# A change to a kernel

A Trainium2 kernel in raw Bass. Each change is traced through the code before it is run; then its result is given, and at the end why.

## The inputs

From the reference program:

~~~python
kernel_name = 'mk_xattn_seq_d1_seqx_r4_ef9d15'
~~~

The reference program's inputs, by name, type and shape:

~~~text
x: float32 [4, 512, 512]
ctx_2048: float32 [4, 64, 512]
L0_xattn_ln1_scale: float32 [512]
L0_xattn_ln1_offset: float32 [512]
L0_xattn_wq1: float32 [512, 2048]
L0_xattn_bq1: float32 [2048]
L0_xattn_wk1: float32 [512, 2048]
L0_xattn_bk1: float32 [2048]
L0_xattn_wv1: float32 [512, 2048]
L0_xattn_bv1: float32 [2048]
L0_xattn_wo1: float32 [2048, 512]
L0_xattn_bo1: float32 [512]
L0_xattn_bias_k1: float32 [1, 1, 16, 128]
L0_xattn_bias_v1: float32 [1, 1, 16, 128]
L0_xattn_ln2_scale: float32 [512]
L0_xattn_ln2_offset: float32 [512]
L0_xattn_wq2: float32 [512, 2048]
L0_xattn_bq2: float32 [2048]
L0_xattn_wk2: float32 [512, 2048]
L0_xattn_bk2: float32 [2048]
L0_xattn_wv2: float32 [512, 2048]
L0_xattn_bv2: float32 [2048]
L0_xattn_wo2: float32 [2048, 512]
L0_xattn_bo2: float32 [512]
L0_xattn_bias_k2: float32 [1, 1, 16, 128]
L0_xattn_bias_v2: float32 [1, 1, 16, 128]
L0_xattn_ln_mlp_scale: float32 [512]
L0_xattn_ln_mlp_offset: float32 [512]
L0_xattn_w_fc1: float32 [512, 2048]
L0_xattn_b_fc1: float32 [2048]
L0_xattn_w_fc2: float32 [2048, 512]
L0_xattn_b_fc2: float32 [512]
~~~

## The kernel

This version passes the check below. Parts that the changes do not touch are left out, as marked.

~~~python
import concourse.bass as bass
from concourse import mybir
from contextlib import ExitStack
F32 = mybir.dt.float32
F16 = mybir.dt.float16
U32 = mybir.dt.uint32
ALU = mybir.AluOpType
ACT = mybir.ActivationFunctionType
AX = mybir.AxisListType
RMAX = bass.bass_isa.ReduceOp.max
P = 128
B, Q, S, D, H, K, F = 4, 512, 64, 512, 16, 128, 2048
LAYERS = 2
C = D // P
TPB = Q // P
T = B * TPB
HS = H * S
BS = B * S
J = H // 2
G = 2
GH = H // G
FC = F // P
BLK = 512
EPS = 1e-5
QK_SCALE = float(K) ** -0.5
TOP = 2.0 ** 14
XTOP = 2.0 ** 11
LN_MAX = 23.0
EXP_MASK = 0x7F800000
WPARTS = 4
WB = FC // WPARTS
MLP_AHEAD = 3
W1_AT, W1_OUT = 8, 6
W2_AT, W2_OUT = 2, 0
VW_BANKS = 6
V_BQ, V_BK, V_BV, V_BIASK, V_BIASV, V_LNS = 0, H, 2 * H, 3 * H, 4 * H, 5 * H
# ... lines 37 to 43 left out
def program(nc, x_d, ctx_d, w_d, vec_d, rows_d, w12_d, y_d):
    with ExitStack() as ctx:
        def sb(name, shape, dt=F32):
            return ctx.enter_context(nc.sbuf_tensor(name, shape, dt))
        def sem(name):
            return ctx.enter_context(nc.semaphore(name))
# ... lines 50 to 57 left out
        hT = sb("hT", [P, 2, 2 * C, P], F16)
        xh = sb("xh", [P, D])
        xs = sb("xs", [P, 2, D], F16)
        crow = sb("crow", [P, D])
        vec = sb("vec", [P, V_ALL])
        kvb = sb("kvb", [P, LAYERS, 2, H])
        bq = sb("bq", [P, H])
        ones = sb("ones", [P, 1])
        neg_half = sb("neg_half", [P, 1])
        stats = sb("stats", [P, 6])
# ... lines 68 to 73 stand in the diff
        tot = sb("tot", [P, 2, H])
        mx = sb("mx", [P, 2, H])
        mw = sb("mw", [P, FC])
        lm = sb("lm", [P, 24])
        gm = sb("gm", [P, 24])
        msc = sb("msc", [P, G, C])
        up = sb("up", [P, 8])
# ... lines 81 to 85 left out
        UP_M, UP_VW, UP_H, UP_W1, UP_W2, UP_G = 0, 2, 3, 4, 5, 6
        def gm_layer(l):
            return 8 + 8 * l
        m16 = mreg[:].rearrange("p h n -> p (h n)").bitcast(F16).rearrange(
            "p (h b c a s) -> p h b c a s", h=H, b=B, c=C, a=2)
        mblk = mreg[:].rearrange("p h (u n) -> p (h u) n", u=2)
        mblk16 = mreg[:].rearrange("p h n -> p (h n)").bitcast(F16).rearrange("p (k a n) -> p k a n", a=2, n=BLK)
        v16 = vreg[:].rearrange("p b j n -> p (b j n)").bitcast(F16).rearrange(
            "p (b j a n) -> p b j a n", b=B, j=J, a=2)
        vblk = vreg[:].rearrange("p b j n -> p (b j) n")
        vblk16 = vreg[:].rearrange("p b j n -> p (b j n)").bitcast(F16).rearrange("p (k a n) -> p k a n", a=2, n=BLK)
        cT = ls[:, 0].rearrange("p (c s) -> p c s", c=C)
        look = ls[:, 1].rearrange("p (s n) -> p s n", s=2)
        ctemp = ph[:].rearrange("p a n -> p (a n)").bitcast(F32).rearrange("p (s n) -> p s n", s=2)
        orow = qk_bias[:, 0, GH * S:]
        qk_flat = qk_bias[:].rearrange("p b n -> p (b n)")
# ... lines 102 to 107 stand in the diff
            return mreg[:, h, 0:BLK]
        def wqv_at(h):
# ... lines 110 to 114 left out
        def mlp_rows_at(b):
            flat = vblk16[:, 0:4] if b == 0 else mblk16[:, W2_AT + FC + 4 * (b - 1):W2_AT + FC + 4 * b]
            return flat.rearrange("p k a n -> p (k a n)").rearrange("p (q e t) -> p q e t", q=TPB, e=2 * C)
        pairs = [ctx.enter_context(nc.psum_tensor(f"pair{s}", [P, 2 * BLK], F32)) for s in range(2)]
        kvp = [ctx.enter_context(nc.psum_tensor(f"kvp{s}", [P, BLK], F32)) for s in range(2)]
        acc = [ctx.enter_context(nc.psum_tensor(f"acc{s}", [P, BLK], F32)) for s in range(2)]
# ... lines 121 to 124 left out
        s_row = sem("s_row")
        s_mrow = sem("s_mrow")
        s_x = [sem(f"s_x{b}") for b in range(B)]
        s_wk = [sem(f"s_wk{j}") for j in range(J)]
        s_wq = [sem(f"s_wq{j}") for j in range(J)]
        s_wv = [sem(f"s_wv{j}") for j in range(J)]
        s_wo = [sem(f"s_wo{j}") for j in range(J)]
        s_w1 = [sem(f"s_w1_{k}") for k in range(WPARTS)]
        s_w2 = [sem(f"s_w2_{k}") for k in range(WPARTS)]
        s_look = [sem(f"s_look{k}") for k in range(2)]
        s_hT = [sem(f"s_hT{k}") for k in range(2)]
        s_hm = [sem(f"s_hm{b}") for b in range(B)]
# ... lines 137 to 148 left out
        s_lookmag = sem("s_lookmag")
# ... lines 150 to 154 left out
        s_mhi = sem("s_mhi")
        s_mlo = sem("s_mlo")
# ... lines 157 to 159 left out
        s_crow = sem("s_crow")
# ... lines 161 to 164 left out
        s_bn = sem("s_bn")
        s_mv = sem("s_mv")
# ... lines 167 to 174 stand in the diff
        s_ls = sem("s_ls")
        s_top = sem("s_top")
# ... lines 177 to 185 left out
        s_plo = sem("s_plo")
        s_pv = sem("s_pv")
        s_xc = sem("s_xc")
        s_xr = sem("s_xr")
        s_mlpsc = sem("s_mlpsc")
        s_whi = sem("s_whi")
        s_wlo = sem("s_wlo")
# ... lines 193 to 197 left out
        s_fc2 = sem("s_fc2")
        s_y = sem("s_y")
# ... lines 200 to 217 stand in the diff
        def _(sp):
            x_v = x_d.rearrange("(i p) d -> p i d", p=P)
# ... lines 220 to 222 left out
            def load_wk(l, j):
                sp.dma_start(mreg[:, 2 * j:2 * j + 2, 0:BLK], w_src(l, WK, j)).then_inc(s_wk[j], 16)
# ... lines 225 to 231 stand in the diff
            def load_x(b):
# ... lines 233 to 248 stand in the diff
                    sp.wait_ge(s_pv, n - 1)
                sp.dma_start_transpose(pt_hi[:, n % 2], ph[:, 0]).then_inc(s_pthi[n % 2], 16)
            def turn_lo(n):
                sp.wait_ge(s_plo, n + 1)
                if n >= 1:
                    sp.wait_ge(s_pv, n)
                sp.dma_start_transpose(pt_lo[:], ph[:, 1]).then_inc(s_ptlo, 16)
# ... lines 256 to 264 left out
            load_wq(0, J - 1)
            sp.wait_ge(s_acc0, 1)
            sp.dma_start(crow[0:1, :], rows_d[R_BO:R_BO + 1, :]).then_inc(s_row, 16)
            load_x(0)
            for j in range(J):
# ... lines 270 to 287 stand in the diff
                        turn_rows(base + i + 2)
                    if last:
                        if i == 6:
# ... lines 291 to 311 stand in the diff
                            sp.wait_ge(s_ls, 2 * (base + 2 * TPB))
                            load_orow(l + 1)
                        if i >= 8:
                            load_wk(l + 1, i - 8)
                        if i >= 9:
                            sp.wait_ge(s_pv, base + 2 * TPB)
                            load_wq(l + 1, i - 9)
                if not last:
# ... lines 320 to 323 left out
                    sp.dma_start(crow[0:1, :], rows_d[R_BO + l + 1:R_BO + l + 2, :]).then_inc(s_row, 16)
                    sp.wait_ge(s_pv, base + T)
                    for j in range(J):
                        load_wo(l + 1, j)
# ... lines 328 to 342 stand in the diff
                    sp.dma_start(y_v[:, i, :], x[:, i, :]).then_inc(s_out, 16)
            sp.wait_ge(s_out, 16 * T)
        @block.gpsimd
        def _(pool):
# ... lines 347 to 349 left out
            def all_max(count, at, cols):
                pool.wait_ge(s_lm, count)
                g.partition_all_reduce(gm[:, at:at + cols], lm[:, at:at + cols], P, RMAX).then_inc(s_gm, 1)
            def rstd_of(n):
                pool.wait_ge(s_mv, n + 1)
                g.tensor_scalar(ve[:], mv[:, 1:2], EPS, XTOP ** -2, ALU.add, ALU.mult).then_inc(s_ve, 1)
                pool.wait_ge(s_ve, n + 1)
                pool.wait_ge(s_const, 1)
                g.tensor_tensor(rstd[:], ve[:], neg_half[:], ALU.pow).then_inc(s_rstd, 1)
# ... lines 359 to 377 stand in the diff
                g.tensor_tensor(v, v, tot[:, n % 2, :].unsqueeze(2).to_broadcast([P, H, S]), ALU.mult).then_inc(s_prob, 1)
            def crow_part(l, h):
                pool.wait_ge(s_wo[h // 2], 16 * (l + 1))
                o = l * V_LAYER + V_BIASV + h
                g.tensor_scalar(ctemp[:, h % 2], wo_at(h), vec[:, o:o + 1], 1.0, ALU.mult, ALU.mult).then_inc(s_ctemp, 1)
                pool.wait_ge(s_ctemp, H * l + h + 1)
                if h:
                    pool.wait_ge(s_csum, H * l + h)
# ... lines 386 to 397 stand in the diff
                    pool.wait_ge(s_xc, base)
                g.memset(crow[:], 0.0).then_inc(s_acc0, 1)
# ... lines 400 to 402 left out
                all_max(3 + 3 * l, gm_layer(l) + 2, 2)
                if l:
# ... lines 405 to 419 stand in the diff
                normalise(base)
                rows_lo(base + 3)
                rstd_of(base + 4)
                normalise(base + 1)
# ... lines 424 to 477 stand in the diff
            def kv_evict(l, phase, j):
                u = pair_no(l, phase, j)
                act.wait_ge(s_kvmm, u + 1)
                for hh in range(2):
                    h = 2 * j + hh
                    dst = v_at(h) if phase else k_at(h)
                    last = a.activation(dst, kvp[j % 2][:, hh * BS:(hh + 1) * BS], ACT.Identity,
                                        bias=kvb[:, l, phase, h:h + 1])
                last.then_inc(s_kv, 1)
            def m_head(l, h):
                n = H * l + h
                act.wait_ge(s_qkbmm, n + 1)
                if h == GH:
                    act.wait_ge(s_bq, H * (l + 1))
                a.activation(qk_bias[:, :, h * S:(h + 1) * S], acc[h % 2][:, 0:BS].rearrange("p (b s) -> p b s", b=B),
                             ACT.Copy, scale=QK_SCALE).then_inc(s_qkb, 1)
# ... lines 494 to 518 stand in the diff
                    act.wait_ge(s_vwmm, k + 1 if b == 0 else B * (J * l + j + 1))
                    a.activation(v16[:, b, j, 0], vw_bank[(B * j + b) % VW_BANKS], ACT.Copy,
                                 scale=up[:, UP_VW:UP_VW + 1]).then_inc(s_vhi, 1)
# ... lines 522 to 527 left out
            def probs_hi(n):
                act.wait_ge(s_prob, n + 1)
                if n:
                    act.wait_ge(s_pthi[(n - 1) % 2], 16 * ((n - 1) // 2 + 1))
                a.activation(ph[:, 0], ls[:, n % 2], ACT.Copy, scale=TOP).then_inc(s_phi, 1)
            for l in range(LAYERS):
# ... lines 534 to 536 left out
                for j in range(J):
# ... lines 538 to 570 stand in the diff
                for i in range(2, T):
                    probs_hi(base + i - 1)
                    exps(base + i)
# ... lines 574 to 598 stand in the diff
            chained = [0]
            mags = [0]
            def link(instruction):
                chained[0] += 1
                instruction.then_inc(s_dve, 1)
                dve.wait_ge(s_dve, chained[0])
# ... lines 605 to 631 left out
            def m_scale(l, grp):
                at = gm_layer(l) + 2 * grp
                dve.wait_ge(s_gm, 2 + 3 * l + grp)
                link(v.tensor_scalar(bound[:, 0:1], gm[:, at:at + 1], gm[:, at + 1:at + 2], bound[:, 1 + l:2 + l],
                                     ALU.mult, ALU.mult))
                power(bound[:, 0:1], UP_M + grp)
                o = l * V_LAYER + V_LNS
                v.tensor_scalar(msc[:, grp], vec[:, o:o + C], up[:, UP_M + grp:UP_M + grp + 1], None,
                                ALU.mult).then_inc(s_msc, 1)
                dve.wait_ge(s_msc, G * l + grp + 1)
                link(v.tensor_scalar(dn_l[:, grp:grp + 1], dn[:, UP_M + grp:UP_M + grp + 1], QK_SCALE / XTOP, None,
# ... lines 643 to 655 stand in the diff
                                apply_absolute_value=True).then_inc(s_lookmag, 1)
            def row_stats(n):
                if n < T:
                    dve.wait_ge(s_x[n // TPB], 16)
                else:
                    dve.wait_ge(s_xr, n - T + 1)
                v.bn_stats(stats[:], x[:, n % T, :]).then_inc(s_bn, 1)
                dve.wait_ge(s_bn, n + 1)
                v.bn_aggr(mv[:], stats[:]).then_inc(s_mv, 1)
            def norm_rows(n):
                dve.wait_ge(s_rstd, n + 1)
                if n:
# ... lines 668 to 673 stand in the diff
                    dve.wait_ge(s_vhi, k + 1)
                    v.scalar_tensor_tensor(v16[:, b, j, 1], vw_bank[(B * j + b) % VW_BANKS], up[:, UP_VW:UP_VW + 1],
                                           v16[:, b, j, 0], ALU.mult, ALU.subtract).then_inc(s_vlo, 1)
            def tile_top(n):
                slot = n % 2
                b = n % T // TPB
                for grp in range(G):
                    at = slice(grp * BLK, (grp + 1) * BLK)
# ... lines 682 to 704 left out
            def probs_lo(n):
                dve.wait_ge(s_phi, n + 1)
                if n:
                    dve.wait_ge(s_ptlo, 16 * n)
                v.scalar_tensor_tensor(ph[:, 1], ls[:, n % 2], TOP, ph[:, 0], ALU.mult,
                                       ALU.subtract).then_inc(s_plo, 1)
            def tile_out(n):
                dve.wait_ge(s_pv, n + 1)
                dve.wait_ge(s_xc, n + 1)
                v.scalar_tensor_tensor(x[:, n % T, :], acc[n % 2][:], dn_vw[:, 0:1], x[:, n % T, :],
                                       ALU.mult, ALU.add).then_inc(s_xr, 1)
            def w_lo(k):
                landed, src, dst, col = w_block(k)
                dve.wait_ge(s_whi, k + 1)
                v.scalar_tensor_tensor(dst[:, 1], src, up[:, col:col + 1], dst[:, 0], ALU.mult,
                                       ALU.subtract).then_inc(s_wlo, 1)
# ... lines 721 to 734 left out
            for l in range(LAYERS):
                base = T * l
                last_layer = l == LAYERS - 1
                for j in range(J):
# ... lines 739 to 745 left out
                    if l and j == 3:
# ... lines 747 to 774 stand in the diff
                dve.wait_ge(s_lookmag, FC * (l + 1))
                at = gm_layer(l) + 4
                v.tensor_reduce(lm[:, at:at + 1], mx[:, 0, 0:J], AX.X, ALU.max)
                v.tensor_reduce(lm[:, at + 1:at + 2], mx[:, 1], AX.X, ALU.max)
# ... lines 779 to 794 stand in the diff
                row_stats(base + 4)
                vw_lo(l, 3)
                tile_sums(base + 1)
# ... lines 798 to 803 stand in the diff
                        norm_rows(base + i + 2)
# ... lines 805 to 828 stand in the diff
                        power(gm[:, gm_layer(l) + 6:gm_layer(l) + 7], col)
                        if last_layer:
                            link(v.tensor_tensor(dn_f[:, 1:2], dn[:, UP_W2:UP_W2 + 1], dn[:, UP_G:UP_G + 1], ALU.mult))
                        else:
                            at = gm_layer(l) + 6
                            link(v.tensor_scalar(bound[:, 4:5], gm[:, at:at + 1], bound[:, 3:4], float(D),
                                                 ALU.mult, ALU.mult))
# ... lines 836 to 868 stand in the diff
        def _(pe):
# ... lines 870 to 882 left out
            def m_head(l, h):
# ... lines 884 to 888 left out
                elif l:
# ... lines 890 to 901 stand in the diff
            def vw_pair(l, j):
                pe.wait_ge(s_wo[j], 16 * (l + 1))
                pe.wait_ge(s_kv, pair_no(l, 1, j) + 1)
                for b in range(B):
# ... lines 906 to 914 left out
                    for par in range(2):
                        last = t_.matmul(vw_bank[k % VW_BANKS][par * S:(par + 1) * S, :],
                                         v_at(2 * j + par)[:, b * S:(b + 1) * S], wo_at(2 * j + par),
                                         start=True, stop=True)
                    last.then_inc(s_vwmm, 1)
            def logits(n):
                l, i = divmod(n, T)
                b = i // TPB
# ... lines 923 to 929 stand in the diff
                    pe.wait_ge(s_ls, 2 * (n - 1))
                for grp in range(G):
                    for c in range(C):
                        for half, mhalf in ((0, 0), (0, 1), (1, 0)):
                            last = t_.matmul(pairs[slot][:, grp * BLK:(grp + 1) * BLK], hT[:, slot, half * C + c, :],
# ... lines 935 to 937 left out
            def attend(n):
# ... lines 939 to 947 left out
                for half, vhalves in ((0, (0, 1)), (1, (0,))):
                    if half:
                        pe.wait_ge(s_ptlo, 16 * (n + 1))
                    for j in range(J):
                        for vhalf in vhalves:
                            last = t_.matmul(acc[slot][:], pt_lo[:, j, :] if half else pt_hi[:, slot, j, :],
                                             v16[:, b, j, vhalf], start=(j == 0 and half + vhalf == 0),
                                             stop=(j == J - 1 and half == 1))
                last.then_inc(s_pv, 1)
            def fc1(b, f):
# ... lines 958 to 964 stand in the diff
                for c in range(C):
                    for whalf, half in ((0, 0), (0, 1), (1, 0)):
                        last = t_.matmul(kvp[f % 2][:], w[:, whalf, c * P:(c + 1) * P], rows[:, :, half * C + c, :],
                                         start=(c == 0 and whalf + half == 0), stop=(c == C - 1 and whalf == 1))
                last.then_inc(s_fc1, 1)
# ... lines 970 to 978 stand in the diff
                        pe.wait_ge(s_y, TPB * (b - 1) + q + 1)
                    for half, whalf in ((0, 0), (0, 1), (1, 0)):
                        last = t_.matmul(pairs[q // 2][:, (q % 2) * BLK:(q % 2 + 1) * BLK],
                                         gh[:, f % 2, half, q * P:(q + 1) * P], w[:, whalf],
                                         start=(f == 0 and half + whalf == 0), stop=(f == FC - 1 and half == 1))
                    if f == FC - 1 and q < TPB - 1:
                        last.then_inc(s_fc2t, 1)
                last.then_inc(s_fc2, 1)
            pe.wait_ge(s_const, 1)
            for l in range(LAYERS):
# ... lines 989 to 1003 left out
                pe.wait_ge(s_vlo, B * J * l + 27)
                t_.matmul(acc[0][:], ones[:, 0:1].to_broadcast([P, P]), crow[:], start=True, stop=True).then_inc(s_crowmm, 1)
                for i in range(2, T):
                    logits(base + i)
                    attend(base + i - 2)
# ... lines 1009 to 1025 stand in the diff
    from concourse.bass_utils import run_bass_kernel_spmd
    w = {k.replace("L0_xattn_", ""): np.asarray(v) for k, v in inputs.items()}
# ... lines 1028 to 1056 left out
~~~

## The check

Each version is built for the chip and then run in the instruction-level simulator with its race detector on. The run must end, and the outputs must be finite and agree with the reference within bounds. A version can fail by a data race, a semaphore race, a deadlock, NaN or inf, wrong values, a read of memory that it has not written, or a refusal by the build. The simulator fills memory that was never written with NaN and refuses most reads of bytes that still belong to an earlier tile.

## Change 1, to the kernel above

~~~diff
--- before.py
+++ after.py
@@ -68,6 +68,10 @@
         mv = sb("mv", [P, 2])
         ve = sb("ve", [P, 1])
         rstd = sb("rstd", [P, 1])
+        stats_m = sb("stats_m", [P, 6])
+        mv_m = sb("mv_m", [P, 2])
+        ve_m = sb("ve_m", [P, 1])
+        rstd_m = sb("rstd_m", [P, 1])
         top = sb("top", [P, 2, H])
         ntop = sb("ntop", [P, 2, H])
         etop = sb("etop", [P, 2, H])
@@ -102,6 +106,10 @@
         g32 = qk_flat[:, 0:2 * Q].rearrange("p (s n) -> p s n", s=2)
         gh = qk_flat[:, 2 * Q:4 * Q].bitcast(F16).rearrange("p (s a n) -> p s a n", s=2, a=2)
         srow_m, orow_m = vblk[:, 4], vblk[:, 5]
+        def xh_m(m):
+            return vblk[:, 6] if m < TPB else xh[:]
+        def xs_m(m):
+            return vblk16[:, 7] if m < TPB else xs[:]
         def k_at(h):
             return mreg[:, h, BLK:BLK + BS]
         def wk_at(h):
@@ -167,8 +175,16 @@
         s_ve = sem("s_ve")
         s_rstd = sem("s_rstd")
         s_xh = sem("s_xh")
-        s_xm = sem("s_xm")
-        s_xa = sem("s_xa")
+        s_mbn = sem("s_mbn")
+        s_mmv = sem("s_mmv")
+        s_mve = sem("s_mve")
+        s_mrstd = sem("s_mrstd")
+        s_mxh = sem("s_mxh")
+        s_mxm = sem("s_mxm")
+        s_mxa = sem("s_mxa")
+        s_mxhi = sem("s_mxhi")
+        s_mxlo = sem("s_mxlo")
+        s_mxc = sem("s_mxc")
         s_xhi = sem("s_xhi")
         s_xlo = sem("s_xlo")
         s_L = sem("s_L")
@@ -200,18 +216,21 @@
         block = ctx.enter_context(nc.Block())
         def pair_no(l, phase, j):
             return 2 * J * l + J * phase + j
-        MLP0 = T * LAYERS
+        ATT = T * LAYERS
         def turned(eng, n):
-            if n < MLP0:
-                eng.wait_ge(s_hT[n % 2], 16 * (n // 2 + 1))
-            else:
-                b, q = divmod(n - MLP0, TPB)
-                eng.wait_ge(s_hm[b], 16 * (q + 1))
+            eng.wait_ge(s_hT[n % 2], 16 * (n // 2 + 1))
+        def turned_m(eng, m):
+            eng.wait_ge(s_hm[m // TPB], 16 * (m % TPB + 1))
+        def w1_no(f):
+            return f if f < MLP_AHEAD else 2 * f - MLP_AHEAD + 1
+        def w2_no(f):
+            return MLP_AHEAD + 2 * f if f <= FC - MLP_AHEAD else FC + f
+        w_order = sorted([(w1_no(f), 0, f) for f in range(FC)] + [(w2_no(f), 1, f) for f in range(FC)])
         def w_block(k):
-            f = k // 2
-            if k % 2 == 0:
-                return s_w1[f // WB], vblk[:, W1_AT + f], vblk16[:, W1_OUT + f], UP_W1
-            return s_w2[f // WB], mblk[:, W2_AT + f], mblk16[:, W2_OUT + f], UP_W2
+            _, second, f = w_order[k]
+            if second:
+                return s_w2[f // WB], mblk[:, W2_AT + f], mblk16[:, W2_OUT + f], UP_W2
+            return s_w1[f // WB], vblk[:, W1_AT + f], vblk16[:, W1_OUT + f], UP_W1
         def late_blocks(f):
             return range(2 * (f + MLP_AHEAD), min(2 * (f + MLP_AHEAD + 1), 2 * FC))
         @block.sync
@@ -225,7 +244,7 @@
             def load_wq(l, j):
                 sp.dma_start(vreg[:, 0:2, j, :], w_src(l, WQ, j)).then_inc(s_wq[j], 16)
             def load_wv(l, j):
-                sp.wait_ge(s_mlo, H * l + 2 * j + 2)
+                sp.wait_ge(s_mlo, C * (H * l + 2 * j + 2))
                 sp.dma_start(vreg[:, 0:2, j, :], w_src(l, WV, j)).then_inc(s_wv[j], 16)
             def load_wo(l, j):
                 sp.dma_start(vreg[:, 2:4, j, :], w_src(l, WO, j)).then_inc(s_wo[j], 16)
@@ -233,16 +252,20 @@
                 sp.dma_start(x[:, b * TPB:(b + 1) * TPB, :], x_v[:, b * TPB:(b + 1) * TPB, :]).then_inc(s_x[b], 16)
             def load_orow(l):
                 sp.dma_start(orow, rows_d[R_LNO + l:R_LNO + l + 1, :].to_broadcast([P, D])).then_inc(s_orow, 16)
+            def load_look(l, n):
+                if FC * l + n >= 2:
+                    sp.wait_ge(s_lookmag, FC * l + n - 1)
+                at = (l * FC + n) * BLK
+                sp.dma_start(look[:, n % 2], w12_d[:, at:at + BLK]).then_inc(s_look[n % 2], 16)
             def turn_rows(n):
                 sp.wait_ge(s_xlo, n + 1)
-                src = xs[:].rearrange("p a d -> p (a d)")
-                if n < MLP0:
-                    if n >= 2:
-                        sp.wait_ge(s_L, 2 * (n - 1))
-                    sp.dma_start_transpose(hT[:, n % 2], src).then_inc(s_hT[n % 2], 16)
-                else:
-                    b, q = divmod(n - MLP0, TPB)
-                    sp.dma_start_transpose(mlp_rows_at(b)[:, q], src).then_inc(s_hm[b], 16)
+                if n >= 2:
+                    sp.wait_ge(s_L, 2 * (n - 1))
+                sp.dma_start_transpose(hT[:, n % 2], xs[:].rearrange("p a d -> p (a d)")).then_inc(s_hT[n % 2], 16)
+            def turn_mlp(m):
+                sp.wait_ge(s_mxlo, m + 1)
+                b, q = divmod(m, TPB)
+                sp.dma_start_transpose(mlp_rows_at(b)[:, q], xs_m(m).rearrange("p a d -> p (a d)")).then_inc(s_hm[b], 16)
             def turn_hi(n):
                 sp.wait_ge(s_phi, n + 1)
                 if n >= 2:
@@ -270,18 +293,26 @@
                 load_wo(0, j)
             for l in range(LAYERS):
                 base = T * l
+                load_look(l, 0)
+                load_look(l, 1)
                 for j in range(J):
                     load_wv(l, j)
-                if l == 0:
-                    for b in range(1, B):
-                        load_x(b)
+                    load_look(l, j + 2)
+                for n in range(J + 2, FC):
+                    load_look(l, n)
                 turn_rows(base)
                 turn_rows(base + 1)
+                if l == 0:
+                    load_x(1)
                 turn_rows(base + 2)
+                if l == 0:
+                    load_x(2)
                 last = l == LAYERS - 1
                 for i in range(1, T):
                     turn_hi(base + i - 1)
                     turn_lo(base + i - 1)
+                    if l == 0 and i == 1:
+                        load_x(3)
                     if not last and i == T - 1:
                         sp.dma_start(cT, ctx_d.rearrange("p (c s) -> p c s", c=C)).then_inc(s_ctx, 16)
                     if i + 2 < T:
@@ -291,21 +322,17 @@
                             sp.wait_ge(s_pv, base + TPB)
                             sp.dma_start(srow_m, rows_d[R_MLP_S:R_MLP_S + 1, :].to_broadcast([P, D])).then_inc(s_mrow, 16)
                             sp.dma_start(orow_m, rows_d[R_MLP_O:R_MLP_O + 1, :].to_broadcast([P, D])).then_inc(s_mrow, 16)
+                        if i >= 8 and i % 2 == 0:
+                            turn_mlp((i - 8) // 2)
                         for n in range(WPARTS):
-                            if i == 10 + n:
+                            if i == 10 + n + n // 2:
                                 sp.wait_ge(s_pv, base + 2 * TPB + TPB * (n // 2))
                                 at = W1_AT + n * WB
                                 sp.dma_start(vblk[:, at:at + WB, :].rearrange("p k n -> p (k n)"),
                                              w12_d[:, n * WB * BLK:(n + 1) * WB * BLK]).then_inc(s_w1[n], 16)
-                        if i == 13:
-                            turn_rows(MLP0)
-                        if i == 14:
-                            turn_rows(MLP0 + 1)
-                            turn_rows(MLP0 + 2)
-                            sp.wait_ge(s_xc, MLP0)
+                        if i == 15:
+                            sp.wait_ge(s_xc, ATT)
                             sp.dma_start(crow[:], rows_d[R_BFC2:R_BFC2 + 1, :].to_broadcast([P, D])).then_inc(s_row, 16)
-                        if i == 15:
-                            turn_rows(MLP0 + 3)
                     else:
                         if i == 8:
                             sp.wait_ge(s_L, 2 * (base + 2 * TPB))
@@ -328,15 +355,16 @@
                 else:
                     sp.wait_ge(s_L, 2 * (base + T))
                     for n in range(WPARTS):
+                        if n == 1:
+                            turn_hi(base + T - 1)
+                            turn_lo(base + T - 1)
                         at = W2_AT + n * WB
                         src = w12_d[:, FC * BLK + n * WB * BLK:FC * BLK + (n + 1) * WB * BLK]
                         sp.dma_start(mblk[:, at:at + WB, :].rearrange("p k n -> p (k n)"), src).then_inc(s_w2[n], 16)
-                    turn_hi(base + T - 1)
-                    turn_lo(base + T - 1)
             for b in range(B):
                 if b + 1 < B:
                     for q in range(TPB):
-                        turn_rows(MLP0 + TPB * (b + 1) + q)
+                        turn_mlp(TPB * (b + 1) + q)
                 for q in range(TPB):
                     i = TPB * b + q
                     sp.wait_ge(s_y, i + 1)
@@ -359,19 +387,28 @@
             def rows_lo(n):
                 pool.wait_ge(s_xhi, n + 1)
                 g.tensor_tensor(xs[:, 1], xh[:], xs[:, 0], ALU.subtract).then_inc(s_xlo, 1)
-            def mlp_affine(n):
-                pool.wait_ge(s_xh, n + 1)
+            def rstd_mlp(m):
+                pool.wait_ge(s_mmv, m + 1)
+                g.tensor_scalar(ve_m[:], mv_m[:, 1:2], EPS, XTOP ** -2, ALU.add, ALU.mult).then_inc(s_mve, 1)
+                pool.wait_ge(s_mve, m + 1)
+                g.tensor_tensor(rstd_m[:], ve_m[:], neg_half[:], ALU.pow).then_inc(s_mrstd, 1)
+            def affine_mlp(m):
+                pool.wait_ge(s_mxh, m + 1)
                 pool.wait_ge(s_mlpsc, 1)
-                g.tensor_tensor(xh[:], xh[:], srow_m, ALU.mult).then_inc(s_xm, 1)
-                pool.wait_ge(s_xm, n - MLP0 + 1)
-                g.tensor_tensor(xh[:], xh[:], orow_m, ALU.add).then_inc(s_xa, 1)
+                g.tensor_tensor(xh_m(m), xh_m(m), srow_m, ALU.mult).then_inc(s_mxm, 1)
+                pool.wait_ge(s_mxm, m + 1)
+                g.tensor_tensor(xh_m(m), xh_m(m), orow_m, ALU.add).then_inc(s_mxa, 1)
+            def lo_mlp(m):
+                pool.wait_ge(s_mxhi, m + 1)
+                g.tensor_tensor(xs_m(m)[:, 1], xh_m(m), xs_m(m)[:, 0], ALU.subtract).then_inc(s_mxlo, 1)
             def add_crow(n):
                 pool.wait_ge(s_xh, n + 1)
-                if n < MLP0:
-                    pool.wait_ge(s_crow, n // T + 1)
-                else:
-                    pool.wait_ge(s_row, 16 * (LAYERS + 1))
+                pool.wait_ge(s_crow, n // T + 1)
                 g.tensor_tensor(x[:, n % T, :], x[:, n % T, :], crow[:], ALU.add).then_inc(s_xc, 1)
+            def add_crow_mlp(m):
+                pool.wait_ge(s_mxh, m + 1)
+                pool.wait_ge(s_row, 16 * (LAYERS + 1))
+                g.tensor_tensor(x[:, m, :], x[:, m, :], crow[:], ALU.add).then_inc(s_mxc, 1)
             def normalise(n):
                 pool.wait_ge(s_rc, n + 1)
                 v = ls[:, n % 2].rearrange("p (h s) -> p h s", h=H)
@@ -386,12 +423,6 @@
                 else:
                     pool.wait_ge(s_row, 16 * (l + 1))
                 g.tensor_tensor(crow[:], crow[:], ctemp[:, h % 2], ALU.add).then_inc(s_csum, 1)
-            def w_hi(k):
-                landed, src, dst, col = w_block(k)
-                pool.wait_ge(landed, 16)
-                if k >= 4:
-                    pool.wait_ge(s_wlo, k - 3)
-                g.tensor_scalar(dst[:, 0], src, up[:, col:col + 1], 1.0, ALU.mult, ALU.mult).then_inc(s_whi, 1)
             for l in range(LAYERS):
                 base = T * l
                 if l:
@@ -405,15 +436,13 @@
                     pool.wait_ge(s_ptlo, 16 * base)
                 else:
                     pool.wait_ge(s_vec, 16)
-                for h in range(GH):
+                for h in range(H):
                     crow_part(l, h)
                 rstd_of(base)
                 rows_lo(base)
                 rstd_of(base + 1)
                 rows_lo(base + 1)
                 rstd_of(base + 2)
-                for h in range(GH, H):
-                    crow_part(l, h)
                 all_max(4 + 3 * l, gm_layer(l) + 4, 3)
                 rows_lo(base + 2)
                 rstd_of(base + 3)
@@ -424,54 +453,43 @@
                 for i in range(4):
                     add_crow(base + i)
                 for i in range(2, T):
+                    late = l == LAYERS - 1 and i >= 6
+                    q = (i - 6) // 2
                     if i + 2 < T:
                         add_crow(base + i + 2)
                     if i + 3 < T:
                         rstd_of(base + i + 3)
                     if i + 2 < T:
                         rows_lo(base + i + 2)
-                    if l == LAYERS - 1:
-                        if i == 13:
-                            rstd_of(MLP0)
-                            mlp_affine(MLP0)
-                            rows_lo(MLP0)
-                            rstd_of(MLP0 + 1)
-                        if i == 14:
-                            mlp_affine(MLP0 + 1)
-                            rows_lo(MLP0 + 1)
-                            rstd_of(MLP0 + 2)
-                            mlp_affine(MLP0 + 2)
-                            rows_lo(MLP0 + 2)
-                            rstd_of(MLP0 + 3)
-                        if i == 15:
-                            mlp_affine(MLP0 + 3)
-                            w_hi(0)
-                            rows_lo(MLP0 + 3)
+                    if late and i % 2 == 0 and q > 0:
+                        lo_mlp(q - 1)
                     normalise(base + i)
-            for k in range(1, 2 * MLP_AHEAD):
-                w_hi(k)
-            for q in range(TPB):
-                add_crow(MLP0 + q)
+                    if late and q < TPB:
+                        if i % 2 == 0:
+                            rstd_mlp(q)
+                        else:
+                            affine_mlp(q)
             for b in range(B):
                 for f in range(FC):
                     n = FC * b + f
-                    row = MLP0 + TPB * (b + 1) + f // 4
-                    if b + 1 < B and f % 4 == 0:
-                        rstd_of(row)
+                    m = TPB * (b + 1) + f // 3
+                    more = b + 1 < B and f < 12
+                    if more and f % 3 == 0:
+                        rstd_mlp(m)
+                    if more and f % 3 == 2:
+                        lo_mlp(m)
                     pool.wait_ge(s_gelu, n + 1)
                     if n >= 2:
                         pool.wait_ge(s_fc2, n - 1)
                     g.tensor_scalar(gh[:, f % 2, 0], g32[:, f % 2], up[:, UP_G:UP_G + 1], 1.0,
                                     ALU.mult, ALU.mult).then_inc(s_ghi, 1)
-                    if b == 0:
-                        for k in late_blocks(f):
-                            w_hi(k)
-                    if b + 1 < B and f % 4 == 1:
-                        mlp_affine(row)
-                    if b + 1 < B and f % 4 == 2:
-                        rows_lo(row)
-                    if b + 1 < B and f % 4 == 3:
-                        add_crow(row)
+                    if more and f % 3 == 1:
+                        affine_mlp(m)
+                    if f >= 12:
+                        if b == 0:
+                            add_crow_mlp(f - 12)
+                        if b + 1 < B:
+                            add_crow_mlp(TPB * (b + 1) + f - 12)
         @block.scalar
         def _(act):
             a = nc.scalar
@@ -494,25 +512,30 @@
                 act.wait_ge(s_mmm, n + 1)
                 act.wait_ge(s_msc, G * l + h // GH + 1)
                 for c in range(C):
-                    last = a.activation(m16[:, h, :, c, 0, :],
-                                        pairs[h % 2][:, c * BS:(c + 1) * BS].rearrange("p (b s) -> p b s", b=B),
-                                        ACT.Copy, scale=msc[:, h // GH, c:c + 1])
-                last.then_inc(s_mhi, 1)
-            def look_at(l, n):
-                if l:
-                    act.wait_ge(s_plo, T * l)
-                if FC * l + n >= 2:
-                    act.wait_ge(s_lookmag, FC * l + n - 1)
-                at = (l * FC + n) * BLK
-                act.dma_start(look[:, n % 2], w12_d[:, at:at + BLK]).then_inc(s_look[n % 2], 16)
+                    a.activation(m16[:, h, :, c, 0, :],
+                                 pairs[h % 2][:, c * BS:(c + 1) * BS].rearrange("p (b s) -> p b s", b=B),
+                                 ACT.Copy, scale=msc[:, h // GH, c:c + 1]).then_inc(s_mhi, 1)
             def rows_hi(n):
-                if n < MLP0:
-                    act.wait_ge(s_xh, n + 1)
-                else:
-                    act.wait_ge(s_xa, n - MLP0 + 1)
+                act.wait_ge(s_xh, n + 1)
                 if n:
                     turned(act, n - 1)
                 a.activation(xs[:, 0], xh[:], ACT.Copy).then_inc(s_xhi, 1)
+            def hi_mlp(m):
+                act.wait_ge(s_mxa, m + 1)
+                if m == TPB:
+                    turned(act, ATT - 1)
+                if m:
+                    turned_m(act, m - 1)
+                a.activation(xs_m(m)[:, 0], xh_m(m), ACT.Copy).then_inc(s_mxhi, 1)
+            def w_hi(k):
+                landed, src, dst, col = w_block(k)
+                act.wait_ge(landed, 16)
+                if k == 0:
+                    act.wait_ge(s_mxlo, TPB)
+                    turned_m(act, TPB - 1)
+                if k >= 2:
+                    act.wait_ge(s_wlo, k - 1 if k < 4 else k - 3)
+                a.activation(dst[:, 0], src, ACT.Copy, scale=up[:, col:col + 1]).then_inc(s_whi, 1)
             def vw_hi(l, j):
                 for b in range(B):
                     k = B * (J * l + j) + b
@@ -538,33 +561,24 @@
                     kv_evict(l, 0, j)
                 for h in range(H):
                     m_head(l, h)
-                    if h == 1:
-                        look_at(l, 0)
-                        look_at(l, 1)
-                    if h == 5:
-                        look_at(l, 2)
-                    if h == 9:
-                        look_at(l, 3)
                 for j in range(J):
                     kv_evict(l, 1, j)
-                    if j < 6:
-                        look_at(l, 4 + 2 * j)
-                        look_at(l, 5 + 2 * j)
-                    if j == 2:
+                    if j == 3:
                         rows_hi(base)
-                    if j == 4:
+                    if j == 5:
                         rows_hi(base + 1)
+                rows_hi(base + 2)
                 exps(base)
-                rows_hi(base + 2)
                 act.wait_ge(s_vwsc, l + 1)
                 act.wait_ge(s_csum, H * (l + 1))
                 vw_hi(l, 0)
                 vw_hi(l, 1)
+                probs_hi(base)
+                vw_hi(l, 2)
                 exps(base + 1)
-                vw_hi(l, 2)
-                probs_hi(base)
+                vw_hi(l, 3)
                 rows_hi(base + 3)
-                for j in range(3, J):
+                for j in range(4, J):
                     vw_hi(l, j)
                 act.wait_ge(s_crowmm, l + 1)
                 a.activation(crow[:], acc[0][:], ACT.Copy).then_inc(s_crow, 1)
@@ -574,25 +588,28 @@
                     if i + 2 < T:
                         rows_hi(base + i + 2)
                     if l == LAYERS - 1:
-                        if i == 13:
-                            rows_hi(MLP0)
-                        if i == 14:
-                            rows_hi(MLP0 + 1)
-                            rows_hi(MLP0 + 2)
+                        if i >= 8 and i % 2 == 0:
+                            hi_mlp((i - 8) // 2)
                         if i == 15:
-                            rows_hi(MLP0 + 3)
+                            for k in range(MLP_AHEAD):
+                                w_hi(k)
                 probs_hi(base + T - 1)
+            for k in range(MLP_AHEAD, 2 * MLP_AHEAD):
+                w_hi(k)
             for b in range(B):
                 for f in range(FC):
                     n = FC * b + f
-                    if b + 1 < B and f % 4 == 2:
-                        rows_hi(MLP0 + TPB * (b + 1) + f // 4)
+                    if b + 1 < B and f < 12 and f % 3 == 2:
+                        hi_mlp(TPB * (b + 1) + f // 3)
                     act.wait_ge(s_fc1, n + 1)
                     if n >= 2:
                         act.wait_ge(s_g, n - 1)
                     o = V_BFC1 + f
                     a.activation(g32[:, f % 2], kvp[f % 2][:], ACT.Gelu, scale=dn_f[:, 0:1],
                                  bias=vec[:, o:o + 1]).then_inc(s_gelu, 1)
+                    if b == 0:
+                        for k in late_blocks(f):
+                            w_hi(k)
         @block.vector
         def _(dve):
             v = nc.vector
@@ -643,13 +660,12 @@
                                      ALU.mult))
             def m_lo(l, h):
                 n = H * l + h
-                dve.wait_ge(s_mhi, n + 1)
                 for c in range(C):
-                    last = v.scalar_tensor_tensor(m16[:, h, :, c, 1, :],
-                                                  pairs[h % 2][:, c * BS:(c + 1) * BS].rearrange("p (b s) -> p b s", b=B),
-                                                  msc[:, h // GH, c:c + 1], m16[:, h, :, c, 0, :],
-                                                  ALU.mult, ALU.subtract)
-                last.then_inc(s_mlo, 1)
+                    dve.wait_ge(s_mhi, C * n + c + 1)
+                    v.scalar_tensor_tensor(m16[:, h, :, c, 1, :],
+                                           pairs[h % 2][:, c * BS:(c + 1) * BS].rearrange("p (b s) -> p b s", b=B),
+                                           msc[:, h // GH, c:c + 1], m16[:, h, :, c, 0, :],
+                                           ALU.mult, ALU.subtract).then_inc(s_mlo, 1)
             def look_mag(l, n):
                 dve.wait_ge(s_look[n % 2], 16 * (FC // 2 * l + n // 2 + 1))
                 v.tensor_reduce(mw[:, n:n + 1], look[:, n % 2], AX.X, ALU.max,
@@ -668,6 +684,19 @@
                     dve.wait_ge(s_xlo, n)
                 v.tensor_scalar(xh[:], x[:, n % T, :], mv[:, 0:1], rstd[:, 0:1], ALU.subtract,
                                 ALU.mult).then_inc(s_xh, 1)
+            def stats_mlp(m):
+                dve.wait_ge(s_xr, T * (LAYERS - 1) + m + 1)
+                v.bn_stats(stats_m[:], x[:, m, :]).then_inc(s_mbn, 1)
+                dve.wait_ge(s_mbn, m + 1)
+                v.bn_aggr(mv_m[:], stats_m[:]).then_inc(s_mmv, 1)
+            def norm_mlp(m):
+                dve.wait_ge(s_mrstd, m + 1)
+                if m == TPB:
+                    dve.wait_ge(s_xlo, ATT)
+                if m:
+                    dve.wait_ge(s_mxlo, m)
+                v.tensor_scalar(xh_m(m), x[:, m, :], mv_m[:, 0:1], rstd_m[:, 0:1], ALU.subtract,
+                                ALU.mult).then_inc(s_mxh, 1)
             def vw_lo(l, j):
                 for b in range(B):
                     k = B * (J * l + j) + b
@@ -747,28 +776,29 @@
                         tile_out(base - 1)
                     if j == J // 2 - 1:
                         m_max(l, 0)
-                    if j == J // 2:
+                    if j == J - 2:
                         m_scale(l, 0)
                 m_max(l, 1)
-                m_scale(l, 1)
                 for h in range(H):
+                    if h == GH - 2:
+                        m_scale(l, 1)
                     m_lo(l, h)
-                    if h % 4 == 3:
-                        look_mag(l, h // 4)
+                    if h % 2:
+                        look_mag(l, h // 2)
                 for j in range(J):
-                    if j == 0:
+                    if j == 1:
                         row_stats(base)
-                    if j == 2:
+                    if j == 3:
                         norm_rows(base)
                         row_stats(base + 1)
-                    if j == 4:
+                    if j == 5:
                         norm_rows(base + 1)
                         row_stats(base + 2)
                     dve.wait_ge(s_wo[j], 16 * (l + 1))
                     magnitude(mx[:, 1, 2 * j:2 * j + 2], vreg[:, 2:4, j, :])
-                    if j < 6:
-                        look_mag(l, 4 + 2 * j)
-                        look_mag(l, 5 + 2 * j)
+                    if j < J // 2:
+                        look_mag(l, J + 2 * j)
+                        look_mag(l, J + 2 * j + 1)
                     dve.wait_ge(s_kv, pair_no(l, 1, j) + 1)
                     magnitude(mx[:, 0, j:j + 1], vreg[:, 1, j, :])
                 dve.wait_ge(s_mag, mags[0])
@@ -779,16 +809,16 @@
                 v.tensor_reduce(lm[:, at + 2:at + 3], mw[:], AX.X, ALU.max).then_inc(s_lm, 1)
                 norm_rows(base + 2)
                 row_stats(base + 3)
+                tile_top(base)
                 dve.wait_ge(s_gm, 4 + 3 * l)
                 link(v.tensor_scalar(bound[:, 0:1], gm[:, at:at + 1], gm[:, at + 1:at + 2], float(K), ALU.mult, ALU.mult))
                 power(bound[:, 0:1], UP_VW)
                 v.tensor_scalar(dn_vw[:], dn[:, UP_VW:UP_VW + 1], 1.0 / TOP, None, ALU.mult).then_inc(s_vwsc, 1)
                 dve.wait_ge(s_vwsc, l + 1)
-                tile_top(base)
                 vw_lo(l, 0)
                 tile_sums(base)
+                vw_lo(l, 1)
                 tile_top(base + 1)
-                vw_lo(l, 1)
                 vw_lo(l, 2)
                 probs_lo(base)
                 norm_rows(base + 3)
@@ -798,6 +828,8 @@
                 for j in range(4, J):
                     vw_lo(l, j)
                 for i in range(2, T):
+                    late = last_layer and i >= 6
+                    q = (i - 6) // 2
                     tile_top(base + i)
                     probs_lo(base + i - 1)
                     if i + 2 < T:
@@ -805,24 +837,16 @@
                     if i + 3 < T:
                         row_stats(base + i + 3)
                     tile_out(base + i - 2)
-                    if last_layer:
-                        if i == 12:
-                            dve.wait_ge(s_mrow, 32)
-                            link(v.tensor_scalar(srow_m, srow_m, up[:, UP_H:UP_H + 1], 1.0 / XTOP, ALU.mult, ALU.mult))
-                            v.tensor_scalar(orow_m, orow_m, up[:, UP_H:UP_H + 1], None,
-                                            ALU.mult).then_inc(s_mlpsc, 1)
-                        if i == 13:
-                            row_stats(MLP0)
-                            norm_rows(MLP0)
-                            row_stats(MLP0 + 1)
-                        if i == 14:
-                            norm_rows(MLP0 + 1)
-                            row_stats(MLP0 + 2)
-                            norm_rows(MLP0 + 2)
-                            row_stats(MLP0 + 3)
-                        if i == 15:
-                            norm_rows(MLP0 + 3)
-                            w_lo(0)
+                    if last_layer and i == 7:
+                        dve.wait_ge(s_mrow, 32)
+                        link(v.tensor_scalar(srow_m, srow_m, up[:, UP_H:UP_H + 1], 1.0 / XTOP, ALU.mult, ALU.mult))
+                        v.tensor_scalar(orow_m, orow_m, up[:, UP_H:UP_H + 1], None,
+                                        ALU.mult).then_inc(s_mlpsc, 1)
+                    if late and q < TPB:
+                        if i % 2 == 0:
+                            stats_mlp(q)
+                        else:
+                            norm_mlp(q)
                     tile_sums(base + i)
                     if i == 3:
                         col = UP_W2 if last_layer else UP_W1
@@ -836,33 +860,36 @@
                             link(v.tensor_tensor(bound[:, 4:5], bound[:, 4:5], gm[:, 4:5], ALU.add))
                             power(bound[:, 4:5], UP_G)
                             link(v.tensor_tensor(dn_f[:, 0:1], dn[:, UP_W1:UP_W1 + 1], dn[:, UP_H:UP_H + 1], ALU.mult))
-            probs_lo(MLP0 - 1)
+            w_lo(0)
             w_lo(1)
-            tile_out(MLP0 - 2)
-            for k in range(2, 2 * MLP_AHEAD):
+            w_lo(2)
+            probs_lo(ATT - 1)
+            tile_out(ATT - 2)
+            for k in range(MLP_AHEAD, 2 * MLP_AHEAD):
                 w_lo(k)
-            tile_out(MLP0 - 1)
+            tile_out(ATT - 1)
             for b in range(B):
                 for f in range(FC):
                     n = FC * b + f
-                    row = MLP0 + TPB * (b + 1) + f // 4
-                    if b + 1 < B and f % 4 == 0:
-                        row_stats(row)
+                    m = TPB * (b + 1) + f // 3
+                    more = b + 1 < B and f < 12
+                    if more and f % 3 == 0:
+                        stats_mlp(m)
                     dve.wait_ge(s_ghi, n + 1)
                     v.scalar_tensor_tensor(gh[:, f % 2, 1], g32[:, f % 2], up[:, UP_G:UP_G + 1], gh[:, f % 2, 0],
                                            ALU.mult, ALU.subtract).then_inc(s_g, 1)
                     if b == 0:
                         for k in late_blocks(f):
                             w_lo(k)
-                    if b + 1 < B and f % 4 == 0:
-                        norm_rows(row)
+                    if more and f % 3 == 0:
+                        norm_mlp(m)
                 for q in range(TPB):
                     i = TPB * b + q
                     if q < TPB - 1:
                         dve.wait_ge(s_fc2t, (TPB - 1) * b + q + 1)
                     else:
                         dve.wait_ge(s_fc2, FC * (b + 1))
-                    dve.wait_ge(s_xc, MLP0 + i + 1)
+                    dve.wait_ge(s_mxc, i + 1)
                     v.scalar_tensor_tensor(x[:, i, :], pairs[q // 2][:, (q % 2) * BLK:(q % 2 + 1) * BLK], dn_f[:, 1:2],
                                            x[:, i, :], ALU.mult, ALU.add).then_inc(s_y, 1)
         @block.tensor
@@ -890,12 +917,12 @@
                     pe.wait_ge(s_xr, T * l)
                 t_.matmul(acc[h % 2][:, 0:BS], bq[:, h:h + 1].to_broadcast([P, P]), k_at(h),
                           start=True, stop=True).then_inc(s_qkbmm, 1)
-                if h >= 2:
-                    pe.wait_ge(s_mlo, n - 1)
-                elif l:
+                pe.wait_ge(s_wq[h // 2], 16 * (l + 1))
+                if h < 2 and l:
                     pe.wait_ge(s_ls, 2 * T * l)
-                pe.wait_ge(s_wq[h // 2], 16 * (l + 1))
                 for c in range(C):
+                    if h >= 2:
+                        pe.wait_ge(s_mlo, C * (n - 2) + c + 1)
                     last = t_.matmul(pairs[h % 2][:, c * BS:(c + 1) * BS], wqv_at(h)[:, c * P:(c + 1) * P], k_at(h),
                                      start=True, stop=True)
                 last.then_inc(s_mmm, 1)
@@ -923,7 +950,7 @@
                 slot = n % 2
                 pe.wait_ge(s_hT[slot], 16 * (n // 2 + 1))
                 if i == 0:
-                    pe.wait_ge(s_mlo, H * (l + 1))
+                    pe.wait_ge(s_mlo, C * H * (l + 1))
                 elif i == 2:
                     pe.wait_ge(s_vlo, B * J * l + 30)
                 if i >= 2:
@@ -958,7 +985,7 @@
                 n = FC * b + f
                 if n >= 2:
                     pe.wait_ge(s_gelu, n - 1)
-                pe.wait_ge(s_wlo, 2 * f + 1)
+                pe.wait_ge(s_wlo, w1_no(f) + 1)
                 pe.wait_ge(s_hm[b], 16 * TPB)
                 rows = mlp_rows_at(b)
                 w = vblk16[:, W1_OUT + f]
@@ -970,9 +997,9 @@
             def fc2(b, f):
                 n = FC * b + f
                 pe.wait_ge(s_g, n + 1)
-                pe.wait_ge(s_wlo, 2 * f + 2)
+                pe.wait_ge(s_wlo, w2_no(f) + 1)
                 if n == 0:
-                    pe.wait_ge(s_ls, 2 * MLP0)
+                    pe.wait_ge(s_ls, 2 * ATT)
                 w = mblk16[:, W2_OUT + f]
                 for q in range(TPB):
                     if f == 0 and b:
@@ -1009,17 +1036,12 @@
                 attend(base + T - 2)
             fc1(0, 0)
             fc1(0, 1)
-            attend(MLP0 - 1)
+            attend(ATT - 1)
             fc2(0, 0)
-            for b in range(B):
-                if b:
-                    fc1(b, 0)
-                    fc1(b, 1)
-                    fc2(b, 0)
-                for f in range(1, FC):
-                    if f + 1 < FC:
-                        fc1(b, f + 1)
-                    fc2(b, f)
+            for n in range(1, B * FC):
+                if n + 1 < B * FC:
+                    fc1((n + 1) // FC, (n + 1) % FC)
+                fc2(n // FC, n % FC)
 def kernel(**inputs):
     import numpy as np
     import concourse.bacc as bacc
~~~

### Trace

1. Hunks in order.
- Buffers: separate `stats_m`, `mv_m`, `ve_m`, `rstd_m`. `xh_m`/`xs_m` use vblk 6 and 7 for m < 4, else `xh`/`xs`.
- Semaphores: `s_xm`/`s_xa` go, ten `s_m*` come.
- Helpers: `turned` splits, and `w_order` gives the 32 weight blocks a new order.
- SP: `load_look` moves here from ACT. `s_mlo` now counts C per head. `turn_mlp` goes into the even attention trips 8 to 14, and x loads and w1/w2 loads shift.
- Pool: `w_hi` removed, MLP rows split into stages, `crow_part` unbroken, MLP crow adds moved.
- ACT: `s_mhi` per c, `hi_mlp`, `w_hi` added, vw/probs reordered.
- DVE: `m_lo` per c, `m_scale` moved, stats/norm for MLP, `w_lo` order.
- PE: `m_head` waits per c, `w1_no`/`w2_no` waits, one flat fc loop.

2. Look loads on SP. `look` is ls slot 1. The old `act.wait_ge(s_plo, T * l)` is gone. For l=1, SP has already passed `sp.wait_ge(s_pv, base + T)` in layer 0. `attend(15)` waits `s_ptlo`, which follows `s_plo` 16, so the last reads of ls[:,1] are done. Load n waits `s_lookmag` FC*l+n-1, which covers look n-2. The two loads sharing `s_look[n % 2]` are thus never in flight together. Closed.

3. Does that queue deadlock? SP trip j waits `s_mlo` 4*(16l+2j+2), then `s_lookmag` 16l+j+1. DVE runs `look_mag(l, h // 2)` after m_lo(2j+1), and look j was loaded two trips earlier. Looks 8 to 15 run on DVE at j=0..3, with `load_look(10)` needing look 8, loaded at j=6. Row stats 0 to 3 need only `s_x[0]`. Stats of row 4 need `load_x(1)`, issued after turn_rows(1), which has no dependence on row 4. Closed.

4. MLP rows inside attention. `norm_mlp(0)` at i=7 writes vblk[6], part of v16 for b=0. DVE has just run `tile_out(base + 5)`, waiting `s_pv` base+6, past the last b=0 reader (base+3). At i=8 SP turns row 0 into vblk16[0:4], also b=0. Order per row: stats at i=6, rstd on Pool after normalise(6), norm and affine at 7, hi and lo at 8. The last row gets lo at i=14, and `w_hi(0)` at ACT i=15 waits `s_mxlo` 4 and the turn of row 3 before taking vblk 6. No cycle. w1 part 2 (vblk 16..19, b=2) waits `s_pv` base+12 at i=13; PE issues attend(base+11) in its trip 13, whose inputs SP turned in trip 12. Closed.

5. `m_head`/`m_lo` per c. `pairs[h%2]` is [P, 1024] fp32, two banks; each c takes BS=256 columns, so c=0 and c=1 share a bank. ACT increments `s_mhi` after c=0 and goes on to read c=1. DVE waits `s_mhi` C*n+1 and reads c=0 of that same bank, all partitions. Old code waited for all four. Nothing keeps the two apart. Likewise PE for head h waits `s_mlo` 4(n-2)+1, then writes columns 0:256 while DVE may read 256:512 of the same bank for head h-2. The Trainium skill's PSUM page says two engines on one bank and quadrant at once collide, disjoint columns and read against read included. Bytes do not overlap, but this is a bank conflict on the chip. Whether the detector counts it is not shown, so the remaining trace matters.

6. The weight order. `w1_no`: 0,1,2 for f=0..2, then 2f-2: 4,6,...,28. `w2_no`: 3+2f for f≤13, giving 3,5,...,29; then f=14 is 30 and f=15 is 31. All of 0..31 appear once. PE waits `w1_no(f) + 1` and `w2_no(f) + 1` match it.

7. Overwriting of raw blocks. Raw W1 f is at vblk 8+f and its output at 6+f, so output f lies on raw f-2. W2 is the same: raw 2+f, output f. `w_hi(k)` must therefore wait for `w_lo` of block f-2, which reads `src`. The wait is `s_wlo, k - 1 if k < 4 else k - 3`.
- k=2 (W1 f=2) needs w_lo(0), value 1: the wait is 1.
- k=4 (W1 f=3) needs w_lo(1), value 2: its own wait is 1, but k=3 already waited 2 on ACT.
- k=6 needs 3, waits 3. k=7 (W2 f=2) needs w_lo(3), value 4, waits 4.
- k=28 (W1 f=15) lies on raw f=13, k=24: needs 25, waits 25.
- k=29 (W2 f=13) lies on raw f=11, k=25: needs 26, waits 26.
- k=30 (W2 f=14) lies on raw f=12, k=27: needs 28, waits 27.
- k=31 (W2 f=15) lies on raw f=13, k=29: needs 30, waits 28.
The last two are short, by 1 and by 2.

8. Does something else order them? `late_blocks(12)` is 30, 31. ACT issues them after gelu n=12, which waited `s_fc1` 13 and `s_g` 11. `s_g` 11 marks g of n=10 on DVE, which precedes that trip's w_lo(26), w_lo(27). PE reached fc1(12) after fc2(10), whose `s_wlo` wait is w2_no(10)+1 = 24; fc1(12) itself waits 23. Earlier ACT waits reach `s_wlo` 26. Pool's `s_ghi` is not waited by ACT. So w_lo(29), on DVE after g(11), is ordered by nothing: at `s_wlo` 28 ACT may run `w_hi(31)`, writing mblk16[15, 0], while DVE still reads mblk[15] as the raw `src` of w_lo(29). Same bytes: mblk16 block 15 aliases mblk block 15, hi half being its first 1024 bytes. Similarly w_hi(30) writes block 14 against w_lo(27) reading it. The issue order on ACT and DVE does not relate the two engines.

9. Could these shortfalls become a deadlock instead? The waits are too low, not too high. fc1(13) waits `s_wlo` 25 and fc2(13) waits 30; w_hi(29) was issued at ACT n=11, so w_lo(29) can arrive. w_hi(30) needs 27, met by DVE after g(10). No cycle.

10. Remaining places. `hi_mlp(4)` and `norm_mlp(4)` take over `xh`/`xs` after `turned(act, ATT - 1)` and `s_xlo` ATT. `add_crow_mlp` for batch 0 runs at f=12..15 of b=0 and DVE's y update waits `s_mxc` i+1; batch b+1 rows are added in index order after those. Closed. New [P,1] operands are SBUF ones on ACT, DVE or Pool; `w_hi` on ACT reads and writes SBUF. The four new tensors hold 40 bytes per partition.

11. Weighing. The first exposure is the shared bank in `m_head`/`m_lo` of layer 0. The second is a same-byte write after read, w_hi(31) against w_lo(29), unordered by any printed wait, caused by keeping `k - 3` while the order changes stride at k=30. Both are races, and no deadlock or build refusal was found. Forecast: a data race.

Verdict before the run: it fails with a data race (chance of passing: 5 in 100).

### Result

The version failed with a data race.

~~~text
PsumBankConflict: PSUM bank conflict (core 0): DVE READ(pair0) and the earlier Activation READ(pair0) both use PSUM bank 0, partitions 0-31, and nothing orders them: the earlier instruction is Activation instruction #19 and engine DVE is only synchronized with Activation instructions through #18.
Prior Instruction I-1596 : ACT Activation out=[dt.float16@mreg_set+128:[[32768, 128], [512, 4], [1, 64]]] in=[dt.float32@pair0_set+256:[[1024, 128], [1, 256]], 0, dt.float32@msc_set+1:[[8, 128], [1, 1]], 0] func=ActivationFunctionType.Copy  update:S[s_mhi]++1
Current Instruction I-2832 : DVE TensorScalarPtr wait:S[s_mhi]>=1 out=[dt.float16@mreg_set+64:[[32768, 128], [512, 4], [1, 64]]] in=[dt.float32@pair0_set:[[1024, 128], [1, 256]], dt.float32@msc_set:[[8, 128], [1, 1]], dt.float16@mreg_set:[[32768, 128], [512, 4], [1, 64]]] op0=AluOpType.mult reverse0=False op1=AluOpType.subtract reverse1=False apply_transpose=False is_tensor_scalar_addr=False is_scalar_tensor_tensor=True is_tensor_tensor_scan=False negate_second_output=False  update:S[s_mlo]++1
~~~

## Trying a fix

Step 5 found it: DVE's `s_mhi` wait of 1 leaves Activation #19, the c=1 read at pair0+256, unordered. Both handshakes must count whole banks, two c each. Also mended: step 8's short `s_wlo` waits, and `s_mxc`, whose adds run 0, 4, 1, 5, 2, 6, 3, 7.

~~~diff
--- before.py
+++ after.py
@@ -535,5 +535,5 @@
                     turned_m(act, TPB - 1)
                 if k >= 2:
-                    act.wait_ge(s_wlo, k - 1 if k < 4 else k - 3)
+                    act.wait_ge(s_wlo, k - 1 if k < 4 or k >= 2 * FC - 2 else k - 3)
                 a.activation(dst[:, 0], src, ACT.Copy, scale=up[:, col:col + 1]).then_inc(s_whi, 1)
             def vw_hi(l, j):
@@ -662,5 +662,5 @@
                 n = H * l + h
                 for c in range(C):
-                    dve.wait_ge(s_mhi, C * n + c + 1)
+                    dve.wait_ge(s_mhi, C * n + 2 * (c // 2) + 2)
                     v.scalar_tensor_tensor(m16[:, h, :, c, 1, :],
                                            pairs[h % 2][:, c * BS:(c + 1) * BS].rearrange("p (b s) -> p b s", b=B),
@@ -890,5 +890,5 @@
                     else:
                         dve.wait_ge(s_fc2, FC * (b + 1))
-                    dve.wait_ge(s_mxc, i + 1)
+                    dve.wait_ge(s_mxc, i + 1 if b else 2 * q + 1)
                     v.scalar_tensor_tensor(x[:, i, :], pairs[q // 2][:, (q % 2) * BLK:(q % 2 + 1) * BLK], dn_f[:, 1:2],
                                            x[:, i, :], ALU.mult, ALU.add).then_inc(s_y, 1)
@@ -923,5 +923,5 @@
                 for c in range(C):
                     if h >= 2:
-                        pe.wait_ge(s_mlo, C * (n - 2) + c + 1)
+                        pe.wait_ge(s_mlo, C * (n - 2) + 2 * (c // 2) + 2)
                     last = t_.matmul(pairs[h % 2][:, c * BS:(c + 1) * BS], wqv_at(h)[:, c * P:(c + 1) * P], k_at(h),
                                      start=True, stop=True)
~~~

Waits of 2 and 4 per head hand over one whole bank at a time, in both directions. `w_hi(30)` and `w_hi(31)` now wait for 29 and 30, reached by `w_lo(28)` and `w_lo(29)`, which DVE issues one trip earlier. The `s_mxc` waits 1, 3, 5, 7 cover rows 0 to 3, and no add depends on `s_y`. No cycle is seen. The remaining risk is an order that rests on left-out lines, above all the vw banks. Chance of passing: 77 in 100.

The patched version passed the check.

The pass confirms that handing over whole banks clears the reported conflict; a chip was not used. It tested the `s_wlo` and `s_mxc` edits only together with it, so neither is proven alone. The patch cures the fault and gives up overlap within one bank. `w_hi(30)` waits for 29 where 28 suffices. "no add depends on `s_y`" holds only in batch 0: later adds follow `s_fc2` waits that follow `s_y`, without a cycle.

## Why change 1 failed

The Trainium skill's PSUM page gives the rule: accesses by two engines to one bank and quadrant must be ordered, two reads included, even at disjoint columns. It measured this collision on trn2, mostly with wrong data for the readers, so a chip is exposed to it wherever the two reads overlap in time. Before the change `last.then_inc(s_mhi, 1)` fired after all four copies, and `s_mlo` likewise rose once per head.

The trace in hindsight. The forecast was right, and step 5 decided it; its doubt whether the detector counts a read against a read is settled.

Step 10 is false: "batch b+1 rows are added in index order after those". In b=0 the two sequences alternate. The update of row 3 waits `s_mxc` 4, which the six adds of f=12..14 meet, while the add of row 3 follows the `s_ghi` of f=15. Nothing orders the two: a third race, which no run showed. Rows 1 and 2 are covered all the same, since the updates follow `fc2(0, 15)` and so that `s_ghi`. The patched version waits for 7 at row 3 and lacks the race.

The fault of steps 7 and 8 recounts correctly (28 against 27, 30 against 28), and no run showed it either. The patched version waits for 29 and 30 and lacks it.

To carry over. When a handover through a PSUM tile is split into finer semaphore steps, check that no step hands over part of a 2 KiB bank while the engine that signals still has accesses to make in the same bank and 32-partition quadrant, since two engines reading disjoint columns there already conflict. When one counter serves two interleaved row sequences, write out the order of its increments before trusting a wait on an index.
